# A change to a kernel

A Trainium2 kernel in raw Bass. Each change is traced through the code before it is run; then its result is given, and at the end why.

## The inputs

From the reference program:

~~~python
kernel_name = 'mk_dlrm_tower_d1_rec_r8_887ed9'
~~~

The reference program's inputs, by name, type and shape:

~~~text
r_dense_features: float32 [2048, 128]
ids: int32 [2048, 26]
tbl_0: float32 [1250, 128]
tbl_1: float32 [125000, 128]
tbl_2: float32 [12500, 128]
tbl_3: float32 [1000, 128]
tbl_4: float32 [12500, 128]
tbl_5: float32 [12500, 128]
tbl_6: float32 [12500, 128]
tbl_7: float32 [1000, 128]
tbl_8: float32 [1250, 128]
tbl_9: float32 [1000, 128]
tbl_10: float32 [1000, 128]
tbl_11: float32 [1000, 128]
tbl_12: float32 [12500, 128]
tbl_13: float32 [1000, 128]
tbl_14: float32 [1250, 128]
tbl_15: float32 [1000, 128]
tbl_16: float32 [12500, 128]
tbl_17: float32 [1000, 128]
tbl_18: float32 [12500, 128]
tbl_19: float32 [12500, 128]
tbl_20: float32 [1250, 128]
tbl_21: float32 [1000, 128]
tbl_22: float32 [1000, 128]
tbl_23: float32 [12500, 128]
tbl_24: float32 [1000, 128]
tbl_25: float32 [1000, 128]
W_top1: float32 [607, 512]
b_top1: float32 [512]
W_top2: float32 [512, 256]
b_top2: float32 [256]
W_top3: float32 [256, 1]
~~~

## The kernel

This version passes the check below.

~~~python
from contextlib import ExitStack
import concourse.bass as bass
import numpy as np
from concourse import mybir
BATCH, FIELDS, DIM = 2048, 26, 128
FEATURES = FIELDS + 1
SMALL_ROWS = 1000
ONEHOT = [3, 7, 9, 10, 11, 13, 15, 17]
GATHER = [f for f in range(FIELDS) if f not in ONEHOT]
SLOTS = [0] + [1 + f for f in GATHER] + [1 + f for f in ONEHOT]
HALF = 128
BLOCK = 2 * HALF
BLOCKS = BATCH // BLOCK
SHIFTS = FEATURES // 2
PAIR_F = 9
PAIR_CHUNKS = FEATURES // PAIR_F
PAIR_ROWS = PAIR_F * SHIFTS
N1, N2 = 512, 256
def build_tower(nc, dense_t, gather_ids, onehot_ids, tables, small_tables, row_numbers,
                identity, w1_pairs, w1_dense, b1, w2, b2, w3, out):
    f32, f32r, i32 = mybir.dt.float32, mybir.dt.float32r, mybir.dt.int32
    ALU, ACT = mybir.AluOpType, mybir.ActivationFunctionType
    NG, NO = len(GATHER), len(ONEHOT)
    GROUP = 4
    GROUPS = [(s, min(GROUP, NG - s)) for s in range(0, NG, GROUP)]
    NGR = len(GROUPS)
    TCHUNKS = 8
    TPART = SMALL_ROWS // TCHUNKS
    PAIRS = NO // 2
    QUADS, QROWS = 4, 32
    BANK_ROWS = QROWS // 2
    WRAP = FEATURES + SHIFTS
    TB = BLOCK // QUADS
    XCHUNKS = PAIR_CHUNKS + 1
    K1, K2 = N1 // 128, N2 // 128
    scratch = nc.dram_tensor("interaction_scratch", (FEATURES, WRAP, QUADS, TB), f32,
                             kind="Internal").ap()
    ctx = ExitStack()
    with ctx:
        def sb(name, shape, dt=f32):
            return ctx.enter_context(nc.sbuf_tensor(name, shape, dt))
        def sem(name):
            return ctx.enter_context(nc.semaphore(name))
        ident = sb("ident", [128, 128])
        rownum = sb("rownum", [TPART, TCHUNKS])
        idx = [sb(f"idx{h}", [128, NG], i32) for h in range(2)]
        oh_ids = sb("oh_ids", [TPART, NO, BLOCK], i32)
        rows = [sb(f"rows{h}", [128, NG, DIM]) for h in range(2)]
        EW = HALF * FEATURES
        emb = [sb(f"emb{h}", [128, EW + 32 - FEATURES]) for h in range(2)]
        stage = [sb(f"stage{s}", [128, 1024]) for s in range(2)]
        tbl = [sb(f"tbl_{p}", [TPART, NO, TCHUNKS, DIM], f32r) for p in ("hi", "lo")]
        onehot = [sb(f"onehot{s}", [TPART, TCHUNKS, BLOCK], f32r) for s in range(2)]
        dense = sb("dense", [128, BLOCK])
        inter = sb("inter", [128, WRAP, TB])
        x = sb("x", [128, XCHUNKS, BLOCK])
        xr = [sb(f"x_{p}", [128, XCHUNKS, BLOCK], f32r) for p in ("hi", "lo")]
        w1r = [sb(f"w1_{p}", [128, XCHUNKS, N1], f32r) for p in ("hi", "lo")]
        w2r = [sb(f"w2_{p}", [128, K1, N2], f32r) for p in ("hi", "lo")]
        w3s = sb("w3s", [128, K2])
        b1s = sb("b1s", [128, K1])
        b2s = sb("b2s", [128, K2])
        h1 = sb("h1", [128, K1, BLOCK])
        h1r = [sb(f"h1_{p}", [128, K1, BLOCK], f32r) for p in ("hi", "lo")]
        h2 = sb("h2", [128, K2, BLOCK])
        ycol = sb("ycol", [128, 2 * BLOCKS])
        yrow = sb("yrow", [2 * BLOCKS, 128])
        def pb(name):
            return ctx.enter_context(nc.psum_tensor(name, [128, 512], f32))
        ps_t = [pb(f"ps_t{b}") for b in range(2)]
        ps_o = [pb(f"ps_o{b}") for b in range(2)]
        ps_g = [pb(f"ps_g{b}") for b in range(2)]
        ps_m = [pb(f"ps_m{b}") for b in range(2)]
        last_l1 = [p[:, 0:BLOCK] for p in (ps_m[0], ps_o[0], ps_o[1], ps_t[0])]
        last_l2 = [p[:, 0:BLOCK] for p in ps_g]
        consts_loaded = sem("consts_loaded")
        stage_loaded = [sem(f"stage_loaded{s}") for s in range(2)]
        idx_loaded = [sem(f"idx_loaded{h}") for h in range(2)]
        oh_ids_loaded = sem("oh_ids_loaded")
        dense_loaded = sem("dense_loaded")
        gathered = [[sem(f"gathered{h}_{g}") for g in range(NGR)] for h in range(2)]
        stage_split = sem("stage_split")
        onehot_ready = sem("onehot_ready")
        onehot_used = sem("onehot_used")
        onehot_placed = sem("onehot_placed")
        dense_placed = sem("dense_placed")
        transposed = sem("transposed")
        rows_placed = sem("rows_placed")
        gram_done = sem("gram_done")
        gram_copied = sem("gram_copied")
        inter_stored = sem("inter_stored")
        x_loaded = [sem(f"x_loaded{c}") for c in range(XCHUNKS)]
        stage_hi = sem("stage_hi")
        w1_dense_added = sem("w1_dense_added")
        x_hi = sem("x_hi")
        h1_hi = sem("h1_hi")
        x_split = sem("x_split")
        l1_done = sem("l1_done")
        h1_ready = sem("h1_ready")
        h1_split = sem("h1_split")
        l2_done = sem("l2_done")
        h2_ready = sem("h2_ready")
        l3_done = sem("l3_done")
        y_copied = sem("y_copied")
        y_turned = sem("y_turned")
        y_row = sem("y_row")
        pool_step, sp_step, dve_step = sem("pool_step"), sem("sp_step"), sem("dve_step")
        out_stored = sem("out_stored")
        def wait(eng, s, value):
            if not isinstance(value, int) or value > 0:
                eng.wait_ge(s, value)
        items = [(small_tables[k].rearrange("(p c) d -> p (c d)", c=TCHUNKS), TPART, TCHUNKS * DIM)
                 for k in range(NO)]
        items += [(w1_pairs[:, 0:2, :].rearrange("p c n -> p (c n)"), PAIR_ROWS, 2 * N1),
                  (w1_pairs[:, 2, :], PAIR_ROWS, N1),
                  (w1_dense.rearrange("p c n -> p (c n)"), 128, 2 * N1),
                  (w2.rearrange("p c n -> p (c n)"), 128, K1 * N2)]
        DENSE_ITEM = NO + 2
        def split_of(n):
            if n < NO:
                parts = [t[:, n, :, :].rearrange("p c d -> p (c d)") for t in tbl]
            elif n == NO:
                parts = [t[0:PAIR_ROWS, 0:2, :].rearrange("p c n -> p (c n)") for t in w1r]
            elif n == NO + 1:
                parts = [t[0:PAIR_ROWS, 2, :] for t in w1r]
            elif n == DENSE_ITEM:
                parts = [t[:, PAIR_CHUNKS, :] for t in w1r]
            else:
                parts = [t[:, :, :].rearrange("p c n -> p (c n)") for t in w2r]
            return (N1 if n in (NO + 1, DENSE_ITEM) else 1024, *parts)
        block = ctx.enter_context(nc.Block())
        @block.sync
        def _(sp):
            def load_idx(i, h):
                sp.dma_start(idx[h][:, :], gather_ids[2 * i + h]).then_inc(idx_loaded[h], 16)
            def load_oh_ids(i):
                src = onehot_ids[i]
                sp.dma_start(oh_ids[:, :, :].rearrange("p k b -> p (k b)"),
                             src.to_broadcast([TPART, NO * BLOCK])).then_inc(oh_ids_loaded, 16)
            def load_dense(i):
                sp.dma_start(dense[:, :], dense_t[i]).then_inc(dense_loaded, 16)
            def load_stage(n):
                src, r, w = items[n]
                if n >= 2:
                    sp.wait_ge(stage_split, n - 1)
                sp.dma_start(stage[n % 2][0:r, 0:w], src).then_inc(stage_loaded[n % 2], 16)
            def next_gather_load(i):
                sp.wait_ge(transposed, 2 * NGR * i + NGR)
                sp.sem_inc(sp_step, 1)
                load_idx(i + 1, 0)
            def next_block_loads(i):
                sp.wait_ge(onehot_ready, NO * (i + 1))
                sp.sem_inc(sp_step, 1)
                load_oh_ids(i + 1)
                sp.wait_ge(dense_placed, 2 * (i + 1))
                sp.sem_inc(sp_step, 1)
                load_dense(i + 1)
                sp.wait_ge(transposed, 2 * NGR * i + 2 * NGR)
                sp.sem_inc(sp_step, 1)
                load_idx(i + 1, 1)
            def turn_interactions(i):
                wait(sp, x_split, XCHUNKS * i)
                sp.sem_inc(sp_step, 1)
                sp.dma_start(x[:, PAIR_CHUNKS, :], dense_t[i]).then_inc(x_loaded[PAIR_CHUNKS], 16)
                sp.wait_ge(gram_copied, 8 * (i + 1))
                sp.sem_inc(sp_step, 1)
                for j in range(QUADS):
                    sp.dma_start(scratch[:, :, j, :], inter[QROWS * j:QROWS * j + FEATURES, :, :]
                                 ).then_inc(inter_stored, 16)
                sp.wait_ge(inter_stored, 16 * QUADS * (i + 1))
                for c in range(PAIR_CHUNKS):
                    src = bass.AP(tensor=scratch.tensor,
                                  offset=(PAIR_F * c * (WRAP + 1) + 1) * BLOCK,
                                  ap=[[(WRAP + 1) * BLOCK, PAIR_F], [BLOCK, SHIFTS], [1, BLOCK]])
                    sp.dma_start(x[0:PAIR_ROWS, c, :], src).then_inc(x_loaded[c], 16)
            load_idx(0, 0)
            load_idx(0, 1)
            sp.dma_start(rownum[:, :], row_numbers).then_inc(consts_loaded, 16)
            load_oh_ids(0)
            load_stage(0)
            load_stage(1)
            load_dense(0)
            for dst, src in ((ident, identity), (w3s, w3), (b1s, b1), (b2s, b2)):
                sp.dma_start(dst[:, :], src).then_inc(consts_loaded, 16)
            for n in range(2, len(items)):
                if n == NO:
                    next_gather_load(0)
                load_stage(n)
            next_block_loads(0)
            turn_interactions(0)
            with sp.Fori(1, BLOCKS - 1) as i:
                next_gather_load(i)
                next_block_loads(i)
                turn_interactions(i)
            turn_interactions(BLOCKS - 1)
            sp.wait_ge(y_row, 1)
            sp.dma_start(out, yrow[:, :]).then_inc(out_stored, 16)
            sp.wait_ge(out_stored, 16)
        @block.gpsimd
        def _(pool):
            def gather_half(i, h):
                pool.wait_ge(idx_loaded[h], 16 * (i + 1))
                for g, (s, n) in enumerate(GROUPS):
                    wait(pool, transposed, 2 * NGR * (i - 1) + NGR * h + g + 1)
                    pool.sem_inc(pool_step, 1)
                    for k in range(s, s + n):
                        pool.indirect_dma_start(
                            rows[h][:, k, :], None, tables[k],
                            bass.IndirectOffsetOnAxis(ap=idx[h][:, k:k + 1], axis=0),
                        ).then_inc(gathered[h][g], 16)
            gather_half(0, 0)
            gather_half(0, 1)
            with pool.Fori(1, BLOCKS) as i:
                gather_half(i, 0)
                gather_half(i, 1)
        @block.tensor
        def _(pe):
            def onehot_lookups(i, u):
                for k in (2 * u, 2 * u + 1):
                    if isinstance(i, int):
                        pe.wait_ge(stage_split, k + 1)
                    pe.wait_ge(onehot_ready, NO * i + k + 1)
                    if k % 2 == 0:
                        wait(pe, onehot_placed, 2 * (PAIRS * i + u - 1))
                    o = ps_o[u % 2][:, BLOCK * (k % 2):BLOCK * (k % 2 + 1)]
                    for c in range(TCHUNKS):
                        for p in range(2):
                            mm = pe.matmul(o, tbl[p][:, k, c, :], onehot[k % 2][:, c, :],
                                           start=(c + p == 0), stop=(c == TCHUNKS - 1 and p == 1))
                    mm.then_inc(onehot_used, 1)
            def transposes(i, h, g):
                s, n = GROUPS[g]
                q = NGR * h + g
                pe.wait_ge(gathered[h][g], 16 * n * (i + 1))
                wait(pe, rows_placed, 2 * NGR * i + q - 1)
                for k in range(n):
                    mm = pe.transpose(ps_t[q % 2][:, 128 * k:128 * (k + 1)], rows[h][:, s + k, :],
                                      ident[:, :])
                mm.then_inc(transposed, 1)
            def grams(i, h, q):
                if q == 0:
                    pe.wait_ge(rows_placed, 2 * NGR * i + NGR * (h + 1))
                    pe.wait_ge(onehot_placed, NO * (i + 1))
                    pe.wait_ge(dense_placed, 2 * (i + 1))
                wait(pe, gram_copied, 2 * (4 * i + 2 * h + q - 1))
                for u in range(BANK_ROWS):
                    for j in range(QUADS):
                        a = (QROWS * j + BANK_ROWS * q + u) * FEATURES
                        mm = pe.matmul(
                            ps_g[q][QROWS * j:QROWS * (j + 1), FEATURES * u:FEATURES * (u + 1)],
                            emb[h][:, a:a + QROWS], emb[h][:, a:a + FEATURES],
                            start=True, stop=True, tile_position=(0, QROWS * j))
                mm.then_inc(gram_done, 1)
            def split_products(o, w, v, chunks, n, ready=None):
                terms = [(c, a, b) for c in chunks for a, b in ((0, 0), (0, 1), (1, 0))]
                for m, (c, a, b) in enumerate(terms):
                    if ready and (a, b) == (0, 0):
                        pe.wait_ge(*ready(c))
                    r = PAIR_ROWS if w is w1r and c < PAIR_CHUNKS else 128
                    mm = pe.matmul(o, w[a][0:r, c, 128 * n:128 * (n + 1)], v[b][0:r, c, :],
                                   start=(m == 0), stop=(m == len(terms) - 1))
                return mm
            def layer1(m, n):
                if n == 0:
                    wait(pe, h2_ready, K2 * m)
                if n == 2:
                    wait(pe, y_copied, m)
                o = ps_m[n // 2][:, BLOCK * (n % 2):BLOCK * (n % 2 + 1)]
                order = (PAIR_CHUNKS, *range(PAIR_CHUNKS))
                split_products(o, w1r, xr, order, n,
                               (lambda c: (x_split, XCHUNKS * m + order.index(c) + 1)) if n == 0 else None
                               ).then_inc(l1_done, 1)
            def layer2(m, n):
                if n == 0:
                    pe.wait_ge(h1_split, K1 * (m + 1))
                o = ps_m[0][:, BLOCK * n:BLOCK * (n + 1)]
                split_products(o, w2r, h1r, range(K1), n).then_inc(l2_done, 1)
            def layer3(m):
                pe.wait_ge(h2_ready, K2 * (m + 1))
                for t in range(2):
                    for c in range(K2):
                        mm = pe.matmul(ps_m[1][:, t:t + 1], h2[:, c, 128 * t:128 * (t + 1)],
                                       w3s[:, c:c + 1], start=(c == 0), stop=(c == K2 - 1))
                mm.then_inc(l3_done, 1)
            def last_layers(m):
                pe.wait_ge(h2_ready, K2 * m)
                pe.wait_ge(rows_placed, 2 * NGR * (m + 1))
                pe.wait_ge(onehot_placed, NO * (m + 1))
                for k, c in enumerate((PAIR_CHUNKS, *range(PAIR_CHUNKS))):
                    pe.wait_ge(x_split, XCHUNKS * m + k + 1)
                    r = PAIR_ROWS if c < PAIR_CHUNKS else 128
                    for n in range(K1):
                        for a, b in ((0, 0), (0, 1), (1, 0)):
                            mm = pe.matmul(last_l1[n], w1r[a][0:r, c, 128 * n:128 * (n + 1)],
                                           xr[b][0:r, c, :], start=(k + a + b == 0),
                                           stop=(k == XCHUNKS - 1 and a == 1))
                        if k == XCHUNKS - 1:
                            mm.then_inc(l1_done, 1)
                for c in range(K1):
                    pe.wait_ge(h1_split, K1 * m + c + 1)
                    if c == 0:
                        pe.wait_ge(gram_copied, 8 * (m + 1))
                    for n in range(K2):
                        for a, b in ((0, 0), (0, 1), (1, 0)):
                            mm = pe.matmul(last_l2[n], w2r[a][:, c, 128 * n:128 * (n + 1)],
                                           h1r[b][:, c, :], start=(c + a + b == 0),
                                           stop=(c == K1 - 1 and a == 1))
                        if c == K1 - 1:
                            mm.then_inc(l2_done, 1)
            def body(i, first=False, last=False):
                for u in range(PAIRS):
                    transposes(i, 0, u)
                    if u == PAIRS - 1:
                        for g in range(PAIRS, NGR):
                            transposes(i, 0, g)
                    onehot_lookups(i, u)
                if first:
                    grams(i, 0, 0)
                    transposes(i, 1, 0)
                    transposes(i, 1, 1)
                    grams(i, 0, 1)
                    for g in range(2, NGR):
                        transposes(i, 1, g)
                    grams(i, 1, 0)
                    grams(i, 1, 1)
                    return
                layer1(i - 1, 0)
                grams(i, 0, 0)
                layer1(i - 1, 1)
                transposes(i, 1, 0)
                layer1(i - 1, 2)
                if last:
                    transposes(i, 1, 1)
                    transposes(i, 1, 2)
                    grams(i, 0, 1)
                    for g in range(3, NGR):
                        transposes(i, 1, g)
                    grams(i, 1, 0)
                    grams(i, 1, 1)
                    layer1(i - 1, 3)
                    layer2(i - 1, 0)
                    layer2(i - 1, 1)
                    layer3(i - 1)
                    return
                layer1(i - 1, 3)
                transposes(i, 1, 1)
                transposes(i, 1, 2)
                grams(i, 0, 1)
                for g in range(3, NGR):
                    transposes(i, 1, g)
                layer2(i - 1, 0)
                grams(i, 1, 0)
                layer2(i - 1, 1)
                grams(i, 1, 1)
                layer3(i - 1)
            pe.wait_ge(consts_loaded, 16 * 5)
            body(0, first=True)
            pe.wait_ge(stage_split, len(items))
            with pe.Fori(1, BLOCKS - 1) as i:
                body(i)
            body(BLOCKS - 1, last=True)
            last_layers(BLOCKS - 1)
            layer3(BLOCKS - 1)
            pe.wait_ge(y_copied, BLOCKS)
            pe.transpose(ps_t[0][0:2 * BLOCKS, 0:128], ycol[:, :], ident[:, :]).then_inc(y_turned, 1)
        @block.scalar
        def _(act):
            def split_hi(n):
                w, hi, lo = split_of(n)
                if n == DENSE_ITEM:
                    act.wait_ge(w1_dense_added, 1)
                act.wait_ge(stage_loaded[n % 2], 16 * (n // 2 + 1))
                nc.scalar.activation(hi, stage[n % 2][0:items[n][1], 0:w], ACT.Copy
                                     ).then_inc(stage_hi, 1)
            def emb_view(h):
                return emb[h][:, 0:EW].rearrange("d (r f) -> d r f", f=FEATURES)
            def place_onehot(i, u):
                if u == 0:
                    wait(act, gram_done, 4 * i)
                act.wait_ge(onehot_used, NO * i + 2 * u + 2)
                f = 1 + NG + 2 * u
                for h in range(2):
                    src = ps_o[u % 2][:, :].rearrange("d (k j h t) -> d k j h t", k=2, h=2, t=QROWS
                                                      )[:, :, :, h, :]
                    dst = emb_view(h)[:, :, f:f + 2].rearrange("d (j t) k -> d k j t", t=QROWS)
                    nc.scalar.activation(dst, src, ACT.Copy).then_inc(onehot_placed, 1)
            def place_rows(i, h, g):
                if g == 0:
                    wait(act, gram_done, 4 * (i - 1) + 2 * (h + 1))
                s, n = GROUPS[g]
                q = NGR * h + g
                act.wait_ge(transposed, 2 * NGR * i + q + 1)
                src = ps_t[q % 2][:, 0:128 * n].rearrange("d (k r) -> d r k", r=128)
                nc.scalar.activation(emb_view(h)[:, :, 1 + s:1 + s + n], src, ACT.Copy
                                     ).then_inc(rows_placed, 1)
            def copy_grams(i, h, q):
                if h == 0 and q == 0:
                    wait(act, inter_stored, 16 * QUADS * i)
                act.wait_ge(gram_done, 4 * i + 2 * h + q + 1)
                src = ps_g[q][:, 0:BANK_ROWS * FEATURES].rearrange("p (t g) -> p g t", g=FEATURES)
                t = QROWS * h + BANK_ROWS * q
                nc.scalar.activation(inter[:, 0:FEATURES, t:t + BANK_ROWS], src, ACT.Copy
                                     ).then_inc(gram_copied, 1)
                nc.scalar.activation(inter[:, FEATURES:WRAP, t:t + BANK_ROWS], src[:, 0:SHIFTS, :],
                                     ACT.Copy).then_inc(gram_copied, 1)
            def relu1(m, bank):
                if bank == 0:
                    wait(act, h1_split, K1 * m)
                act.wait_ge(l1_done, K1 * m + 2 * bank + 2)
                for n in (2 * bank, 2 * bank + 1):
                    nc.scalar.activation(h1[:, n, :], ps_m[bank][:, BLOCK * (n % 2):BLOCK * (n % 2 + 1)],
                                         ACT.Relu, bias=b1s[:, n:n + 1]).then_inc(h1_ready, 1)
            def relu2(m):
                wait(act, l3_done, m)
                act.wait_ge(l2_done, K2 * (m + 1))
                for n in range(K2):
                    nc.scalar.activation(h2[:, n, :], ps_m[0][:, BLOCK * n:BLOCK * (n + 1)],
                                         ACT.Relu, bias=b2s[:, n:n + 1]).then_inc(h2_ready, 1)
            def body(i, first=False, last=False):
                if first:
                    split_hi(0)
                    split_hi(1)
                for u in range(PAIRS):
                    place_rows(i, 0, u)
                    if first and u + 1 < PAIRS:
                        split_hi(2 * u + 2)
                        split_hi(2 * u + 3)
                    if u == PAIRS - 1:
                        for g in range(PAIRS, NGR):
                            place_rows(i, 0, g)
                    place_onehot(i, u)
                if first:
                    for n in range(NO, len(items)):
                        split_hi(n)
                copy_grams(i, 0, 0)
                if not first:
                    relu1(i - 1, 0)
                place_rows(i, 1, 0)
                if first:
                    place_rows(i, 1, 1)
                    copy_grams(i, 0, 1)
                    place_rows(i, 1, 2)
                elif last:
                    place_rows(i, 1, 1)
                    place_rows(i, 1, 2)
                    copy_grams(i, 0, 1)
                else:
                    relu1(i - 1, 1)
                    place_rows(i, 1, 1)
                    place_rows(i, 1, 2)
                    copy_grams(i, 0, 1)
                for g in range(3, NGR):
                    place_rows(i, 1, g)
                copy_grams(i, 1, 0)
                if not first and not last:
                    relu2(i - 1)
                copy_grams(i, 1, 1)
                if last:
                    relu1(i - 1, 1)
                    relu2(i - 1)
            def last_relus(m):
                act.wait_ge(h1_split, K1 * m)
                for n in range(K1):
                    act.wait_ge(l1_done, K1 * m + n + 1)
                    nc.scalar.activation(h1[:, n, :], last_l1[n], ACT.Relu, bias=b1s[:, n:n + 1]
                                         ).then_inc(h1_ready, 1)
                act.wait_ge(l3_done, m)
                for n in range(K2):
                    act.wait_ge(l2_done, K2 * m + n + 1)
                    nc.scalar.activation(h2[:, n, :], last_l2[n], ACT.Relu, bias=b2s[:, n:n + 1]
                                         ).then_inc(h2_ready, 1)
            act.wait_ge(consts_loaded, 16 * 5)
            body(0, first=True)
            with act.Fori(1, BLOCKS - 1) as i:
                body(i)
            body(BLOCKS - 1, last=True)
            last_relus(BLOCKS - 1)
        @block.vector
        def _(dve):
            def split_lo(n):
                r = items[n][1]
                w, hi, lo = split_of(n)
                s = stage[n % 2]
                if n == DENSE_ITEM:
                    dve.wait_ge(stage_loaded[n % 2], 16 * (n // 2 + 1))
                    nc.vector.tensor_tensor(s[:, 0:N1], s[:, 0:N1], s[:, N1:2 * N1], ALU.add
                                            ).then_inc(w1_dense_added, 1)
                dve.wait_ge(stage_hi, n + 1)
                nc.vector.tensor_tensor(lo, s[0:r, 0:w], hi.bitcast(f32), ALU.subtract
                                        ).then_inc(stage_split, 1)
            def make_onehot(i, k):
                if k == 0:
                    dve.wait_ge(oh_ids_loaded, 16 * (i + 1))
                wait(dve, onehot_used, NO * i + k - 1)
                for c in range(TCHUNKS):
                    op = nc.vector.tensor_scalar(onehot[k % 2][:, c, :], oh_ids[:, k, :],
                                                 rownum[:, c:c + 1], None, ALU.is_equal)
                op.then_inc(onehot_ready, 1)
            def place_dense(i):
                dve.wait_ge(dense_loaded, 16 * (i + 1))
                wait(dve, gram_done, 4 * i)
                for h in range(2):
                    src = dense[:, :].rearrange("d (j h t) -> d j h t", h=2, t=QROWS)[:, :, h, :]
                    dst = emb[h][:, 0:EW].rearrange("d (j t f) -> d j t f", t=QROWS, f=FEATURES)
                    nc.vector.tensor_copy(dst[:, :, :, 0], src).then_inc(dense_placed, 1)
            def split_x(m, c):
                k = (c + 1) % XCHUNKS
                if k == 0:
                    wait(dve, l1_done, K1 * m)
                r = 128 if c == PAIR_CHUNKS else PAIR_ROWS
                dve.wait_ge(x_loaded[c], 16 * (m + 1))
                nc.vector.tensor_copy(xr[0][0:r, c, :], x[0:r, c, :]).then_inc(x_hi, 1)
                dve.wait_ge(x_hi, XCHUNKS * m + k + 1)
                nc.vector.tensor_tensor(xr[1][0:r, c, :], x[0:r, c, :],
                                        xr[0][0:r, c, :].bitcast(f32), ALU.subtract
                                        ).then_inc(x_split, 1)
            def split_h1(m):
                wait(dve, l2_done, K2 * m)
                for n in range(K1):
                    dve.wait_ge(h1_ready, K1 * m + n + 1)
                    nc.vector.tensor_copy(h1r[0][:, n, :], h1[:, n, :]).then_inc(h1_hi, 1)
                    dve.wait_ge(h1_hi, K1 * m + n + 1)
                    nc.vector.tensor_tensor(h1r[1][:, n, :], h1[:, n, :],
                                            h1r[0][:, n, :].bitcast(f32), ALU.subtract
                                            ).then_inc(h1_split, 1)
            def copy_y(m):
                dve.wait_ge(l3_done, m + 1)
                dve.sem_inc(dve_step, 1)
                nc.vector.tensor_copy(ycol[:, bass.ds(2 * m, 2)], ps_m[1][:, 0:2]
                                      ).then_inc(y_copied, 1)
            dve.wait_ge(consts_loaded, 16 * 5)
            for h in range(2):
                nc.vector.memset(emb[h][:, EW:], 0.0)
            for k in range(NO):
                split_lo(k)
                make_onehot(0, k)
            place_dense(0)
            for n in range(NO, len(items)):
                split_lo(n)
            for k in range(2):
                make_onehot(1, k)
            def body(i, last=False):
                for k in range(2, 5):
                    make_onehot(i, k)
                place_dense(i)
                split_x(i - 1, PAIR_CHUNKS)
                for k in range(5, NO):
                    make_onehot(i, k)
                for c in range(PAIR_CHUNKS):
                    split_x(i - 1, c)
                split_h1(i - 1)
                if not last:
                    for k in range(2):
                        make_onehot(i + 1, k)
                copy_y(i - 1)
            with dve.Fori(1, BLOCKS - 1) as i:
                body(i)
            body(BLOCKS - 1, last=True)
            for c in (PAIR_CHUNKS, *range(PAIR_CHUNKS)):
                split_x(BLOCKS - 1, c)
            split_h1(BLOCKS - 1)
            copy_y(BLOCKS - 1)
            dve.wait_ge(y_turned, 1)
            nc.vector.tensor_copy(yrow[:, :], ps_t[0][0:2 * BLOCKS, 0:128]).then_inc(y_row, 1)
def kernel(**inputs):
    import concourse.bacc as bacc
    from concourse.bass_utils import run_bass_kernel_spmd
    a = {k: np.asarray(v) for k, v in inputs.items()}
    ids = a["ids"].reshape(BLOCKS, 4, 2, 32, FIELDS)
    gather_ids = ids[..., GATHER].transpose(0, 2, 1, 3, 4).reshape(2 * BLOCKS, HALF, len(GATHER))
    onehot_ids = a["ids"].reshape(BLOCKS, BLOCK, FIELDS)[..., ONEHOT].transpose(0, 2, 1)
    dense_t = a["r_dense_features"].reshape(BLOCKS, BLOCK, DIM).transpose(0, 2, 1)
    w1 = a["W_top1"]
    row_of, n = {}, DIM
    for f in range(FEATURES):
        for g in range(f + 1, FEATURES):
            row_of[f, g] = n
            n += 1
    order = [row_of[tuple(sorted((SLOTS[f], SLOTS[(f + k) % FEATURES])))]
             for f in range(FEATURES) for k in range(1, SHIFTS + 1)]
    w1_pairs = w1[order].reshape(PAIR_CHUNKS, PAIR_ROWS, N1).transpose(1, 0, 2)
    w1_dense = np.stack([w1[:DIM], w1[n:]], axis=1)
    named = {
        "dense_t": dense_t,
        "gather_ids": gather_ids,
        "onehot_ids": onehot_ids.reshape(BLOCKS, 1, len(ONEHOT) * BLOCK),
        "tables": [a[f"tbl_{f}"] for f in GATHER],
        "small_tables": [a[f"tbl_{f}"] for f in ONEHOT],
        "row_numbers": np.arange(SMALL_ROWS, dtype=np.float32).reshape(SMALL_ROWS // 8, 8),
        "identity": np.eye(128, dtype=np.float32),
        "w1_pairs": w1_pairs,
        "w1_dense": w1_dense,
        "b1": a["b_top1"].reshape(N1 // 128, 128).T,
        "w2": a["W_top2"].reshape(N1 // 128, 128, N2).transpose(1, 0, 2),
        "b2": a["b_top2"].reshape(N2 // 128, 128).T,
        "w3": a["W_top3"].reshape(N2 // 128, 128).T,
    }
    nc = bacc.Bacc("TRN2", target_bir_lowering=False, num_devices=1)
    arrays = {}
    def declare(name, array):
        array = np.ascontiguousarray(array)
        arrays[name] = array
        return nc.dram_tensor(name, array.shape, mybir.dt.from_np(array.dtype), kind="ExternalInput").ap()
    args = {}
    for name, v in named.items():
        args[name] = ([declare(f"{name}_{n}", t) for n, t in enumerate(v)] if isinstance(v, list)
                      else declare(name, v))
    args["out"] = nc.dram_tensor("out", (2 * BLOCKS, HALF), mybir.dt.float32, kind="ExternalOutput").ap()
    build_tower(nc, **args)
    result = run_bass_kernel_spmd(nc, [arrays], core_ids=[0])
    return result.results[0]["out"].reshape(BATCH, 1)
~~~

## The check

Each version is built for the chip and then run in the instruction-level simulator with its race detector on. The run must end, and the outputs must be finite and agree with the reference within bounds. A version can fail by a data race, a semaphore race, a deadlock, NaN or inf, wrong values, a read of memory that it has not written, or a refusal by the build. The simulator fills memory that was never written with NaN and refuses most reads of bytes that still belong to an earlier tile.

## Change 1, to the kernel above

~~~diff
--- before.py
+++ after.py
@@ -5,7 +5,7 @@
 BATCH, FIELDS, DIM = 2048, 26, 128
 FEATURES = FIELDS + 1
 SMALL_ROWS = 1000
-ONEHOT = [3, 7, 9, 10, 11, 13, 15, 17]
+ONEHOT = [3, 7, 9, 10, 11, 13, 15, 17, 21]
 GATHER = [f for f in range(FIELDS) if f not in ONEHOT]
 SLOTS = [0] + [1 + f for f in GATHER] + [1 + f for f in ONEHOT]
 HALF = 128
@@ -26,7 +26,8 @@
     NGR = len(GROUPS)
     TCHUNKS = 8
     TPART = SMALL_ROWS // TCHUNKS
-    PAIRS = NO // 2
+    UNITS = [range(k, min(k + 2, NO)) for k in range(0, NO, 2)]
+    NU = len(UNITS)
     QUADS, QROWS = 4, 32
     BANK_ROWS = QROWS // 2
     WRAP = FEATURES + SHIFTS
@@ -48,7 +49,6 @@
         rows = [sb(f"rows{h}", [128, NG, DIM]) for h in range(2)]
         EW = HALF * FEATURES
         emb = [sb(f"emb{h}", [128, EW + 32 - FEATURES]) for h in range(2)]
-        stage = [sb(f"stage{s}", [128, 1024]) for s in range(2)]
         tbl = [sb(f"tbl_{p}", [TPART, NO, TCHUNKS, DIM], f32r) for p in ("hi", "lo")]
         onehot = [sb(f"onehot{s}", [TPART, TCHUNKS, BLOCK], f32r) for s in range(2)]
         dense = sb("dense", [128, BLOCK])
@@ -63,6 +63,7 @@
         h1 = sb("h1", [128, K1, BLOCK])
         h1r = [sb(f"h1_{p}", [128, K1, BLOCK], f32r) for p in ("hi", "lo")]
         h2 = sb("h2", [128, K2, BLOCK])
+        stage = [t[:, :, :].rearrange("p c b -> p (c b)") for t in (x, h1)]
         ycol = sb("ycol", [128, 2 * BLOCKS])
         yrow = sb("yrow", [2 * BLOCKS, 128])
         def pb(name):
@@ -187,6 +188,7 @@
                     next_gather_load(0)
                 load_stage(n)
             next_block_loads(0)
+            sp.wait_ge(stage_split, len(items))
             turn_interactions(0)
             with sp.Fori(1, BLOCKS - 1) as i:
                 next_gather_load(i)
@@ -215,13 +217,14 @@
                 gather_half(i, 1)
         @block.tensor
         def _(pe):
-            def onehot_lookups(i, u):
-                for k in (2 * u, 2 * u + 1):
-                    if isinstance(i, int):
+            def onehot_lookups(i, fields):
+                for k in fields:
+                    u = k // 2
+                    if isinstance(i, int) and i == 0:
                         pe.wait_ge(stage_split, k + 1)
                     pe.wait_ge(onehot_ready, NO * i + k + 1)
                     if k % 2 == 0:
-                        wait(pe, onehot_placed, 2 * (PAIRS * i + u - 1))
+                        wait(pe, onehot_placed, 2 * (NU * i + (u - 1 if u else 0)))
                     o = ps_o[u % 2][:, BLOCK * (k % 2):BLOCK * (k % 2 + 1)]
                     for c in range(TCHUNKS):
                         for p in range(2):
@@ -240,7 +243,7 @@
             def grams(i, h, q):
                 if q == 0:
                     pe.wait_ge(rows_placed, 2 * NGR * i + NGR * (h + 1))
-                    pe.wait_ge(onehot_placed, NO * (i + 1))
+                    pe.wait_ge(onehot_placed, 2 * NU * (i + 1))
                     pe.wait_ge(dense_placed, 2 * (i + 1))
                 wait(pe, gram_copied, 2 * (4 * i + 2 * h + q - 1))
                 for u in range(BANK_ROWS):
@@ -285,7 +288,7 @@
             def last_layers(m):
                 pe.wait_ge(h2_ready, K2 * m)
                 pe.wait_ge(rows_placed, 2 * NGR * (m + 1))
-                pe.wait_ge(onehot_placed, NO * (m + 1))
+                pe.wait_ge(onehot_placed, 2 * NU * (m + 1))
                 for k, c in enumerate((PAIR_CHUNKS, *range(PAIR_CHUNKS))):
                     pe.wait_ge(x_split, XCHUNKS * m + k + 1)
                     r = PAIR_ROWS if c < PAIR_CHUNKS else 128
@@ -308,50 +311,51 @@
                         if c == K1 - 1:
                             mm.then_inc(l2_done, 1)
             def body(i, first=False, last=False):
-                for u in range(PAIRS):
-                    transposes(i, 0, u)
-                    if u == PAIRS - 1:
-                        for g in range(PAIRS, NGR):
-                            transposes(i, 0, g)
-                    onehot_lookups(i, u)
+                if first:
+                    onehot_lookups(i, UNITS[0])
+                for u in range(1, NU):
+                    transposes(i, 0, u - 1)
+                    onehot_lookups(i, UNITS[u])
+                for g in range(NU - 1, NGR):
+                    transposes(i, 0, g)
                 if first:
                     grams(i, 0, 0)
-                    transposes(i, 1, 0)
-                    transposes(i, 1, 1)
+                    for g in range(NGR):
+                        transposes(i, 1, g)
                     grams(i, 0, 1)
-                    for g in range(2, NGR):
-                        transposes(i, 1, g)
+                    onehot_lookups(i + 1, UNITS[0][:1])
                     grams(i, 1, 0)
+                    onehot_lookups(i + 1, UNITS[0][1:])
                     grams(i, 1, 1)
                     return
                 layer1(i - 1, 0)
                 grams(i, 0, 0)
                 layer1(i - 1, 1)
                 transposes(i, 1, 0)
+                transposes(i, 1, 1)
+                grams(i, 0, 1)
                 layer1(i - 1, 2)
                 if last:
-                    transposes(i, 1, 1)
-                    transposes(i, 1, 2)
-                    grams(i, 0, 1)
-                    for g in range(3, NGR):
+                    for g in range(2, NGR):
                         transposes(i, 1, g)
+                    layer1(i - 1, 3)
                     grams(i, 1, 0)
                     grams(i, 1, 1)
-                    layer1(i - 1, 3)
                     layer2(i - 1, 0)
                     layer2(i - 1, 1)
                     layer3(i - 1)
                     return
+                transposes(i, 1, 2)
                 layer1(i - 1, 3)
-                transposes(i, 1, 1)
-                transposes(i, 1, 2)
-                grams(i, 0, 1)
-                for g in range(3, NGR):
+                for g in range(3, NGR - 1):
                     transposes(i, 1, g)
                 layer2(i - 1, 0)
+                transposes(i, 1, NGR - 1)
+                onehot_lookups(i + 1, UNITS[0][:1])
                 grams(i, 1, 0)
                 layer2(i - 1, 1)
                 grams(i, 1, 1)
+                onehot_lookups(i + 1, UNITS[0][1:])
                 layer3(i - 1)
             pe.wait_ge(consts_loaded, 16 * 5)
             body(0, first=True)
@@ -360,6 +364,7 @@
                 body(i)
             body(BLOCKS - 1, last=True)
             last_layers(BLOCKS - 1)
+            pe.wait_ge(y_copied, BLOCKS - 1)
             layer3(BLOCKS - 1)
             pe.wait_ge(y_copied, BLOCKS)
             pe.transpose(ps_t[0][0:2 * BLOCKS, 0:128], ycol[:, :], ident[:, :]).then_inc(y_turned, 1)
@@ -377,12 +382,13 @@
             def place_onehot(i, u):
                 if u == 0:
                     wait(act, gram_done, 4 * i)
-                act.wait_ge(onehot_used, NO * i + 2 * u + 2)
+                n = len(UNITS[u])
+                act.wait_ge(onehot_used, NO * i + 2 * u + n)
                 f = 1 + NG + 2 * u
                 for h in range(2):
-                    src = ps_o[u % 2][:, :].rearrange("d (k j h t) -> d k j h t", k=2, h=2, t=QROWS
-                                                      )[:, :, :, h, :]
-                    dst = emb_view(h)[:, :, f:f + 2].rearrange("d (j t) k -> d k j t", t=QROWS)
+                    src = ps_o[u % 2][:, 0:BLOCK * n].rearrange(
+                        "d (k j h t) -> d k j h t", k=n, h=2, t=QROWS)[:, :, :, h, :]
+                    dst = emb_view(h)[:, :, f:f + n].rearrange("d (j t) k -> d k j t", t=QROWS)
                     nc.scalar.activation(dst, src, ACT.Copy).then_inc(onehot_placed, 1)
             def place_rows(i, h, g):
                 if g == 0:
@@ -418,45 +424,43 @@
                                          ACT.Relu, bias=b2s[:, n:n + 1]).then_inc(h2_ready, 1)
             def body(i, first=False, last=False):
                 if first:
-                    split_hi(0)
-                    split_hi(1)
-                for u in range(PAIRS):
-                    place_rows(i, 0, u)
-                    if first and u + 1 < PAIRS:
-                        split_hi(2 * u + 2)
-                        split_hi(2 * u + 3)
-                    if u == PAIRS - 1:
-                        for g in range(PAIRS, NGR):
-                            place_rows(i, 0, g)
+                    for k in (*UNITS[0], *UNITS[1]):
+                        split_hi(k)
+                place_onehot(i, 0)
+                for u in range(1, NU):
+                    place_rows(i, 0, u - 1)
+                    if first and u + 1 < NU:
+                        for k in UNITS[u + 1]:
+                            split_hi(k)
                     place_onehot(i, u)
+                for g in range(NU - 1, NGR):
+                    place_rows(i, 0, g)
                 if first:
                     for n in range(NO, len(items)):
                         split_hi(n)
+                    copy_grams(i, 0, 0)
+                    for g in range(NGR):
+                        place_rows(i, 1, g)
+                    copy_grams(i, 0, 1)
+                    copy_grams(i, 1, 0)
+                    copy_grams(i, 1, 1)
+                    return
                 copy_grams(i, 0, 0)
-                if not first:
-                    relu1(i - 1, 0)
+                relu1(i - 1, 0)
                 place_rows(i, 1, 0)
-                if first:
-                    place_rows(i, 1, 1)
-                    copy_grams(i, 0, 1)
-                    place_rows(i, 1, 2)
-                elif last:
-                    place_rows(i, 1, 1)
-                    place_rows(i, 1, 2)
-                    copy_grams(i, 0, 1)
-                else:
+                place_rows(i, 1, 1)
+                copy_grams(i, 0, 1)
+                for g in range(2, NGR):
+                    place_rows(i, 1, g)
+                    if g == 2 and not last:
+                        relu1(i - 1, 1)
+                if last:
                     relu1(i - 1, 1)
-                    place_rows(i, 1, 1)
-                    place_rows(i, 1, 2)
-                    copy_grams(i, 0, 1)
-                for g in range(3, NGR):
-                    place_rows(i, 1, g)
                 copy_grams(i, 1, 0)
-                if not first and not last:
+                if not last:
                     relu2(i - 1)
                 copy_grams(i, 1, 1)
                 if last:
-                    relu1(i - 1, 1)
                     relu2(i - 1)
             def last_relus(m):
                 act.wait_ge(h1_split, K1 * m)
@@ -491,7 +495,7 @@
             def make_onehot(i, k):
                 if k == 0:
                     dve.wait_ge(oh_ids_loaded, 16 * (i + 1))
-                wait(dve, onehot_used, NO * i + k - 1)
+                wait(dve, onehot_used, NO * i + (k - 1 if k else 0))
                 for c in range(TCHUNKS):
                     op = nc.vector.tensor_scalar(onehot[k % 2][:, c, :], oh_ids[:, k, :],
                                                  rownum[:, c:c + 1], None, ALU.is_equal)
@@ -531,33 +535,34 @@
             dve.wait_ge(consts_loaded, 16 * 5)
             for h in range(2):
                 nc.vector.memset(emb[h][:, EW:], 0.0)
+            place_dense(0)
             for k in range(NO):
                 split_lo(k)
                 make_onehot(0, k)
-            place_dense(0)
+            for k in range(2):
+                make_onehot(1, k)
             for n in range(NO, len(items)):
                 split_lo(n)
-            for k in range(2):
-                make_onehot(1, k)
             def body(i, last=False):
                 for k in range(2, 5):
                     make_onehot(i, k)
                 place_dense(i)
-                split_x(i - 1, PAIR_CHUNKS)
                 for k in range(5, NO):
                     make_onehot(i, k)
-                for c in range(PAIR_CHUNKS):
+                for c in (PAIR_CHUNKS, *range(PAIR_CHUNKS)):
                     split_x(i - 1, c)
+                if not last:
+                    make_onehot(i + 1, 0)
                 split_h1(i - 1)
                 if not last:
-                    for k in range(2):
-                        make_onehot(i + 1, k)
-                copy_y(i - 1)
+                    make_onehot(i + 1, 1)
+                    copy_y(i - 1)
             with dve.Fori(1, BLOCKS - 1) as i:
                 body(i)
             body(BLOCKS - 1, last=True)
             for c in (PAIR_CHUNKS, *range(PAIR_CHUNKS)):
                 split_x(BLOCKS - 1, c)
+            copy_y(BLOCKS - 2)
             split_h1(BLOCKS - 1)
             copy_y(BLOCKS - 1)
             dve.wait_ge(y_turned, 1)
~~~

### Trace

1. The hunks, in order.
   - `ONEHOT` gains 21: NO = 9, NG = 17, groups 4,4,4,4,1, NGR = 5, len(items) = 13, DENSE_ITEM = 11.
   - `UNITS` / `NU` replace `PAIRS`: [0,1],[2,3],[4,5],[6,7],[8]; NU = 5.
   - `stage` becomes a view of `x` and `h1`.
   - SP waits for `stage_split` 13 before `turn_interactions(0)`.
   - PE: `onehot_lookups` takes fields; `onehot_placed` thresholds use NU; `body` is reordered, with unit 0 of the next block looked up early; a `y_copied` wait precedes the last layer3.
   - ACT: `place_onehot` takes unit length n; `body` is reordered.
   - DVE: the `make_onehot` wait changes for k = 0; `place_dense(0)` moves earlier; `make_onehot(1, 0..1)` moves before the last `split_lo` calls; `body` and the tail are reordered.

2. SBUF space, bytes per partition. ident, rownum and idx take 680; oh_ids 9216; rows 17408; emb 27688; tbl 73728; onehot 16384; dense 1024; inter 10240; x 4096; xr 8192; w1r 16384; w2r 8192; the small constants 32; h1 4096; h1r 8192; h2 2048; ycol and yrow 576. The sum is 208176. The Trainium skill's SBUF page gives about 208 KiB usable, which is 212992. The old total was 208184, so the removed stage buffers pay for the ninth table. Space closes.

3. Does the stage view fit and stay legal? `x` is [128, 4, 256] and `h1` is [128, 4, 256], so both views are 1024 wide, the old stage width. Item 11 now uses stage 1: `16 * (n // 2 + 1)` = 96, and the odd items 1,3,5,7,9,11 are six loads. Item 12 is the seventh even load, 112. The counts close.

4. Can `x` or `h1` be overwritten while it still stages a table? The first `x` load in `turn_interactions(0)` follows `sp.wait_ge(stage_split, len(items))`. The first write of `h1` is `relu1(0, 0)`, behind `l1_done`. The matmuls that raise it come after `pe.wait_ge(stage_split, len(items))`. Both overwrites are ordered.

5. Does an odd NO break the slot alternation? Field 8 uses `onehot[0]`, and so does field 0 of the next block. `wait(dve, onehot_used, NO * i + (k - 1 if k else 0))` gives 9 for (1,0), so field 8 has been consumed. For (1,1) it gives 9, and slot 1 was last read by field 7. For (1,2) it gives 10, after the new field 0. Slots close.

6. PSUM `ps_o`: unit 4 and the next unit 0 both use `ps_o[0]`. Unit 0 of block 1 waits for `onehot_placed` 2*(5*1+0) = 10, all of block 0. Unit 1 also waits for 10, and unit 2 for 12. Each block adds 2*NU = 10 increments. `place_onehot` for u = 4 waits for 9*i + 8 + 1 and reads only columns 0:256, which field 8 writes. No stale half is read.

7. Start of block 0 across engines. SP queues idx, rownum, oh_ids(0), stages 0 and 1, dense(0), constants, then `for n in range(2, len(items))`. DVE runs `place_dense(0)`, then per k `split_lo(k)` and `make_onehot(0, k)`. Trips:
   - k = 0: stage_hi 1, onehot_used 0; stage_split 1, onehot_ready 1.
   - k = 4: `split_lo(4)` needs stage_hi 5. ACT reaches `split_hi(4)` after `place_onehot(0,0)` (onehot_used 2) and `place_rows(0,0,0)` (transposed 1). PE supplies both: lookups 0,1 come first, then transpose 0. `make_onehot(0,4)` needs onehot_used 3, from field 2, whose onehot_placed threshold is 0.
   - k = 8: `split_lo(8)` needs stage_hi 9, after `place_onehot(0,2)` (onehot_used 6) and `place_rows(0,0,2)` (transposed 3). `make_onehot(0,8)` needs onehot_used 7; field 6 waits for onehot_placed 4, which units 0 and 1 give.
   All nine complete: stage_split = 9, onehot_ready = 9, and PE then brings onehot_used to 9.

8. SP over the same span: `load_stage(n)` holds `sp.wait_ge(stage_split, n - 1)`. n = 9 needs 8; at n == NO, `next_gather_load(0)` needs transposed 5, which PE gives after its five h = 0 groups. `load_stage(10)` needs 9 and passes. `load_stage(11)` needs 10, and `load_stage(12)` needs 11. Only then does SP reach `next_block_loads(0)`, which issues `load_oh_ids(1)`.

9. What does DVE do after stage_split = 9? The new order is
   `for k in range(2): make_onehot(1, k)` and then `for n in range(NO, len(items)): split_lo(n)`.
   `make_onehot(1, 0)` begins with `dve.wait_ge(oh_ids_loaded, 16 * (i + 1))`, that is 32. Only `load_oh_ids(0)` has been issued, so the semaphore stands at 16. The second 16 comes from `load_oh_ids(1)`, which SP issues after `load_stage(12)`.

10. Can anything else break that wait? `oh_ids_loaded` is incremented only in `load_oh_ids`; the calls are `load_oh_ids(0)` in the prologue and `load_oh_ids(i + 1)` in `next_block_loads`. `stage_split` is incremented only by `split_lo` on DVE. So SP at `load_stage(11)` waits for stage_split 10, from `split_lo(9)`; DVE sits before it, waiting for oh_ids_loaded 32; and that increment lies behind SP. The cycle has two queues and no outside producer. The old order ran `split_lo` 8..11 before `make_onehot(1, 0)`, which let SP get past its loads.

11. Where do the other engines stop? ACT can run `split_hi(9)` and `split_hi(10)` (stage loads 9 and 10 are issued), then waits for `w1_dense_added` at item 11, which DVE never reaches. PE finishes the h = 0 transposes; its first `grams` needs dense_placed 2, rows_placed 5 and onehot_placed 10, all available, and `copy_grams(0,0,0)` sits behind `split_hi(11)` on ACT. The h = 1 transposes then stall on rows_placed. Pool waits on idx or transposed. None of them feeds oh_ids_loaded or stage_split.

12. Does a fault come sooner? `place_dense(0)` moved ahead of the tables writes column 0 of each `emb` row, while ACT's `place_*` write columns from 1, and grams wait for dense_placed 2. A `stage` slot is reloaded only after `split_lo(n-2)`, which itself waited for `stage_hi`, so the ACT read has ended. The unit-length-one rearrange has k = 1 in both `src` and `dst`, so the shapes agree. No earlier race or refusal appears.

13. Steady-state spots, briefly. In `last_layers`, layer 1 overwrites `ps_m[0]` after `h2_ready` 2*m; `copy_y(BLOCKS - 2)` now comes after the last `split_x`, and the added `y_copied` wait protects `ps_m[1]` before the final layer3. None of this is reached.

14. Weighing: the thresholds, slots, banks and aliases hold, but the `oh_ids_loaded` wait at 32 on DVE and the `stage_split` wait at 10 on SP form a cycle on every schedule, during block 0's prologue. The expected outcome is a stop with queues waiting for ever.

Verdict before the run: it deadlocks (chance of passing: 2 in 100).

### Result

The version deadlocked.

~~~text
DeadlockException: Deadlock detected!
simulate(): machine quiescent with 13 timeline(s) still parked — deadlock:
  Core 0: DVE waits for SP, SP waits for DVE.
  The program has branches, so an instruction said to be still to come may never run.
  Core 0: DVE is stuck at I-2672 (EventSemaphore, just before kernel.py:500): oh_ids_loaded (Sem105) is 16 and must be >= 32. SP I-90 (DMACopy, kernel.py:139) would add 16, but comes 3 instructions after I-85, where SP is stuck; 1 more instruction would add to it.
  Core 0: SP is stuck at I-85 (DMACopy, kernel.py:147): stage_split (Sem117) is 9 and must be >= 10. DVE I-2691 (TensorTensor, kernel.py:493) would add 1, but comes 17 instructions after I-2672, where DVE is stuck; 3 more instructions would add to it.
  Core 0: PE is stuck at I-747 (Matmult, kernel.py:240): rows_placed (Sem123) is 5 and must be >= 6. ACT I-2346 (Activation, kernel.py:400) would add 1, but comes 5 instructions after I-2338, where ACT is stuck; 24 more instructions would add to it.
  Core 0: ACT is stuck at I-2338 (EventSemaphore, just before kernel.py:378): w1_dense_added (Sem132) is 0 and must be >= 1. DVE I-2695 (TensorTensor, kernel.py:490) would add 1, b
~~~

## Trying a fix

Step 10 found this cycle, with steps 8 and 9 supplying its two waits: DVE's `make_onehot(1, 0)` needs `oh_ids_loaded` 32 and has 16, while SP's `load_stage(11)` needs `stage_split` 10 and has 9. The repair puts the remaining `split_lo` calls first again.

~~~diff
--- before.py
+++ after.py
@@ -540,8 +540,8 @@
                 split_lo(k)
                 make_onehot(0, k)
+            for n in range(NO, len(items)):
+                split_lo(n)
             for k in range(2):
                 make_onehot(1, k)
-            for n in range(NO, len(items)):
-                split_lo(n)
             def body(i, last=False):
                 for k in range(2, 5):
~~~

`split_lo(9)` and `split_lo(10)` release SP's last two stage loads, so `load_oh_ids(1)` is issued before DVE waits for 32. PE's early block 1 lookups follow transposes that need nothing from them, so SP can proceed. No space or count changes. The steady loop, the aliased `stage` and the reordered tail were never reached; their waits close on recount, but a hidden race remains the main risk. Chance of passing: 88 in 100.

The patched version passed the check.

The run confirms that the swapped loops remove the cycle and that the kept hunks pass together; it was not run on a chip. The forecast's "the aliased `stage` ... never reached" is false: table loads already used those views, though their overwrites lay ahead. The patch cures the fault, but gives up building block 1's first one-hots before the last splits. SP could instead issue `load_oh_ids(1)`, still behind its `onehot_ready` wait for 9, before `load_stage(11)`.

## Why change 1 failed

A blocking wait may move ahead of work on its queue only if its producer needs none of that work, directly or through another queue. The rule comes from the code and the message. Before the change, the late `split_lo` calls ran before `make_onehot(1, k)` and protected these lines. A chip would hang too (not run): the Trainium skill's hang page lists unsatisfiable semaphore waits as a usual cause.

The trace in hindsight. Steps 8 to 10 decided it, and they hold. Step 7's trips recount correctly, and step 2's sum is 208176 bytes as stated. Step 11 matches ACT's stop; PE's stop is the group with q = 7, since groups q = 5 and 6 need only 4 and 5 of `rows_placed`. The failing run shows that the build accepts the space and that nothing was reported before the stop. It does not reach the overwrites of `x` and `h1` in step 4, the block 1 one-hot builds and lookups of steps 5 and 6, or the steady-state spots of step 13; there the patched version, which keeps those lines, gives a simulator pass. The trace named no second fault, and the run of the patched version showed none.

To carry over. When a change moves a blocking wait ahead of other work on its engine, find the queue position of the instruction that satisfies the wait, and check whether reaching it needs, directly or through another queue, any of the work now placed behind the wait.
